# A change to a kernel

A Trainium2 kernel in raw Bass. Each change is traced through the code before it is run; then its result is given, and at the end why.

## The inputs

From the reference program:

~~~python
kernel_name = 'mk_conv_preact_d2_conv_nchw256_r4_df77d2'
~~~

The reference program's inputs, by name, type and shape:

~~~text
x: float32 [8, 64, 16, 16]
L0_conv_in_proj_w: float32 [324, 64]
L0_conv_conv_w: float32 [128, 4]
L0_conv_conv_b: float32 [128]
L0_conv_dt_bias: float32 [4]
L0_conv_A_log: float32 [4]
L0_conv_D: float32 [4]
L0_conv_norm_w: float32 [64]
L0_conv_out_proj_w: float32 [64, 128]
L0_conv_se_w1: float32 [16, 64]
L0_conv_se_b1: float32 [16]
L0_conv_se_w2: float32 [64, 16]
L0_conv_se_b2: float32 [64]
L1_conv_bn1_g: float32 [64]
L1_conv_bn1_b: float32 [64]
L1_conv_bn1_m: float32 [64]
L1_conv_bn1_v: float32 [64]
L1_conv_conv1_w: float32 [64, 64, 3, 3]
L1_conv_bn2_g: float32 [64]
L1_conv_bn2_b: float32 [64]
L1_conv_bn2_m: float32 [64]
L1_conv_bn2_v: float32 [64]
L1_conv_conv2_w: float32 [64, 64, 3, 3]
L1_conv_threshold: float32 [1]
~~~

## The kernel

This version passes the check below. Parts that the changes do not touch are left out, as marked.

~~~python
from contextlib import ExitStack
import numpy as np
import concourse.bass as bass
from concourse import mybir
ALU = mybir.AluOpType
ACT = mybir.ActivationFunctionType
AX = mybir.AxisListType
F32 = mybir.dt.float32
BF16 = mybir.dt.bfloat16
P = 128
BATCH, CH, SIDE = 8, 64, 16
TOK = SIDE * SIDE
HALF_B = BATCH // 2
COLS = HALF_B * TOK
BANK = 512
HEADS, HDIM, NST, TAPS = 4, 16, 32, 4
CHUNK = 64
TILES = BATCH * TOK // P
IH = TILES * HEADS
PSIDE = SIDE + 2
W33 = 9 * CH
PARTS = 3
GRP = 16
GROUPS = IH // GRP
SELK = 2 * PARTS * GRP
EPS = 1e-5
MAGIC = 1.5 * 2.0 ** 23
LEVELS = 255.0
_z = (1 + np.cos(np.pi * (np.arange(64) + 0.5) / 64)) / 18
_s = np.sqrt(_z)
SERIES = [float(c) for c in np.polyfit(_z, np.arctanh(_s) / _s, 4)]
V_CBX, V_CBB, V_CBC = 4, 9, 14
V_D, V_NW = 15, 16
# ... lines 34 to 36 left out
V_TH = 27
V_DTB, V_ALOG = 28, 32
V_PAIR = 36
V_N = 36 + P
K_ID, K_HALF, K_ROW, K_DELTA, K_SEL = 0, 128, 320, 384, 448
K_N = 480
L_1, L_2, L_3, L_N = 0, 64, 96, 128
A_XS, A_B, A_C, A_Z, A_DT = 0, 64, 96, 128, 192
A_TAP = 128
A_N = 208
B_Z0, B_X0, B_O1, B_O2, B_F1, B_F2 = 0, 64, 128, 192, 256, 288
B_N = 416
UP = TAPS - 1 + TOK
def build(nc, x, wa, cw, wb, vec, cst, c1n, c1t, c2t, out):
    with ExitStack() as ctx:
        def sb(name, shape, dt=F32):
            return ctx.enter_context(nc.sbuf_tensor(name, shape, dt))
        def sem(name):
            return ctx.enter_context(nc.semaphore(name))
# ... lines 56 to 64 left out
        pair = vc[:, V_PAIR:V_PAIR + P]
        half_ones = cs[:, K_HALF:K_HALF + P]
        one_row = cs[0:1, K_HALF:K_HALF + CH]
        cw_sb = sb("cw_sb", [1, TAPS * A_TAP])
# ... lines 69 to 96 left out
        after = sb("after", [P, P])
# ... lines 98 to 158 left out
        sc = sb("sc", [P, 64])
        bnp = sb("bnp", [P, 8])
        ps = ctx.enter_context(nc.psum_tensor("ps", [P, 8, BANK], F32))
        XS, BC, DTB, STAT, WARM, CWB = (0, 1), (2, 3), 4, 7, 6, 0
        LXB, SPREAD, GB, ZB, XTB, BTB = (0, 1), (5, 6), (2, 3), (2, 3), (0, 1), 4
        HB, YI, YA, SSQ, RB, PO = 4, (5, 6), ((0, 1), (2, 3)), (0, 2), ((1, 3), (0, 2)), (4, 7, 5, 6)
        SE, OSUM, CONV = (0, 1), (1, 3), (2, 5)
        ROUNDS = (slice(0, 4, 2), slice(1, 4, 2))
# ... lines 167 to 185 left out
        silu_z, z0_silu, gated0 = sem("silu_z"), sem("z0_silu"), sem("gated0")
        g_half, g_ready, g_sb, m_ready = (sem(n) for n in ("g_half", "g_ready", "g_sb", "m_ready"))
        dt_wide, prefix_sums, lxb_ready, yd_zero, yd_ready, ydx_ready = (
            sem(n) for n in ("dt_wide", "prefix_sums", "lxb_ready", "yd_zero", "yd_ready", "ydx_ready"))
# ... lines 190 to 198 left out
        onep_ready, res_ready, relu1, h1_ready, conv1, relu2, h2_ready, conv2, o_done = (
            sem(n) for n in ("onep_ready", "res_ready", "relu1", "h1_ready", "conv1", "relu2", "h2_ready", "conv2", "o_done"))
        a4_ready, aw_ready, mxr_ready, norm_ready, hard_ready, w_mm, w_copy, w_pool, w_act = (sem(n) for n in ("a4_ready", "aw_ready", "mxr_ready", "norm_ready", "hard_ready", "w_mm", "w_copy", "w_pool", "w_act"))
        std_ready, w_norm, w_int, wq_ready, bn_ready, norm_w_ready, abs_sum, act_sum, w_stats, bn1_ready = (
            sem(n) for n in ("std_ready", "w_norm", "w_int", "wq_ready", "bn_ready", "norm_w_ready", "abs_sum", "act_sum", "w_stats", "bn1_ready"))
        block = ctx.enter_context(nc.Block())
        tiles = [(j, b, k) for j in range(2) for b in range(2) for k in range(2)]
        def tile(j, b, k, h=0):
            return 8 * j + 4 * b + 2 * k + h
        def wide(ap, n):
            return ap.unsqueeze(2).broadcast_to([ap.shape[0], ap.shape[1], n])
        @block.sync
        def _(sp):
            sp.dma_start(x_sb[:, 0:2, :], x[:, 0:2, :]).then_inc(ld_x0, 16)
            sp.dma_start(vc[:, :], vec).then_inc(ld_vec, 16)
            sp.dma_start(wa_sb[:, :], wa).then_inc(ld_wa, 16)
            sp.dma_start(w2t[:, :], c2t).then_inc(ld_w2t, 16)
            sp.dma_start(w1t[:, :], c1t).then_inc(ld_w1t, 16)
            sp.wait_ge(o_done, 1)
            sp.dma_start(out[:, ROUNDS[0], :], o_sb[:, ROUNDS[0], :]).then_inc(st_out, 16)
            for m, b in enumerate((1, 3)):
                sp.wait_ge(o_done, m + 2)
                sp.dma_start(out[:, b, :], o_sb[:, b, :]).then_inc(st_out, 16)
            sp.wait_ge(st_out, 48)
        @block.tensor
        def _(pe):
            mul = nc.tensor.matmul
            def pair_stats(bank, col, turn):
                o = ps[:, bank, col:col + 2 * HALF_B].rearrange("p (b e) -> p b e", e=2)
                pe.wait_ge(mv_ready, turn)
                mul(o, pair, mv[:, :, :], start=True, stop=False)
                pe.wait_ge(msq_ready, turn)
                mul(o[:, :, 1], pair, msq[:, :], start=False, stop=True).then_inc(gm_ready, 1)
            def keep_warm(count, bank=WARM):
                for _ in range(count):
                    mul(ps[:, bank, :], zbf[:, 0:P], zbf[:, :], start=True, stop=True)
            pe.wait_ge(zero_bf, 1)
            keep_warm(13)
            pe.wait_ge(ld_vec, 16)
            pair_stats(STAT, 0, 1)
            pe.wait_ge(ld_cw, 16)
            pe.wait_ge(ones_ready, 1)
            mul(ps[:, CWB, :], onesq[0:1, :], cw_sb[:, :], start=True, stop=True).then_inc(cw_ready, 1)
            mul(ps[:, DTB, 0:IH].rearrange("p (i h) -> p i h", h=HEADS), onesq[0:1, :],
                vc[0:1, V_DTB:V_DTB + HEADS].unsqueeze(1).broadcast_to([1, TILES, HEADS]), start=True, stop=False)
            keep_warm(6)
            pe.wait_ge(ld_wa, 16)
            for j in range(2):
# ... lines 247 to 258 left out
            def half(p):
                return slice(CH * p, CH * p + CH)
            pe.wait_ge(zero_u, 1)
            pe.wait_ge(tap_ready, 1)
            def state_projection(at, bank_col):
                for k in range(TAPS):
                    for h, j, p in halves:
                        for b in range(2):
                            q = 32 * (2 * p + b)
                            last = mul(ps[q:q + 32, BC[j], bank_col:bank_col + TOK], wtap[half(h), k, at:at + 32],
                                       u[half(h), 2 * j + b, k:k + TOK], start=(k == 0), stop=(k == TAPS - 1),
                                       tile_position=(CH * h, q))
                return last
            def x_projection(k):
                for h, j, p in halves:
                    last = mul(ps[half(p), XS[j], :], wtap[half(h), k, A_XS:A_XS + CH], u[half(h), 2 * j:2 * j + 2, k:k + TOK],
                               start=(k == 0), stop=(k == TAPS - 1), tile_position=(CH * h, CH * p))
                return last
# ... lines 277 to 280 left out
            pe.wait_ge(ld_cst, 16)
            nc.tensor.transpose(ps[0:1, STAT, 8:8 + CH], aw[0:CH, 1:2], ident[0:CH, 0:CH])
            mul(ps[:, STAT, 0:1], pair, aw[:, 0:1], start=True, stop=True).then_inc(w_mm, 1)
            state_projection(A_C, TOK).then_inc(c_proj, 1)
            pe.wait_ge(dt_arg, 1)
# ... lines 286 to 292 left out
            mul(pairs[:, 1], after2[:, :], by_k[:, :, 0, :], start=True, stop=False)
            mul(pairs[:, 1], half_ones[:, 0:1].broadcast_to([P, P]), by_k[:, :, 1, :], start=False, stop=True).then_inc(sums_ready, 1)
            def prefix(j, *ts):
                for t in ts:
                    at = HEADS * (8 * j + 2 * t)
                    last = mul(ps[:, LXB[j], P * t:P * t + P], dtw[:, at:at + 8, :].rearrange("p i d -> p (i d)"), upto[:, :],
                               start=True, stop=True)
                return last
# ... lines 301 to 311 left out
            def spread_rows(g):
                if g >= 2:
                    pe.wait_ge(scanned, g - 1)
                j, i4 = divmod(g, 4)
                o = ps[:, SPREAD[g % 2], :].rearrange("p (b h t) -> p b h t", b=2, t=CHUNK)
                for head in range(HEADS):
                    last = mul(o[:, :, head, :], sel[:, HEADS * i4 + head, :], rows3[:, 2 * j:2 * j + 2, :], start=True, stop=True)
                last.then_inc(spread, 1)
            def inner_products(p, b):
                s = slice(64 * p + 32 * b, 64 * p + 32 * b + 32)
                for j in range(2):
                    for c in range(4):
                        k, c2 = divmod(c, 2)
                        t = slice(CHUNK * c, CHUNK * c + CHUNK)
                        col = CHUNK * (4 * j + 2 * k + p)
                        last = mul(ps[half(c2), GB[b], col:col + CHUNK], bc[s, j, t], csilu[s, j, t],
                                   start=True, stop=True, tile_position=(s.start, CH * c2))
                last.then_inc(g_half if p == 0 else g_ready, 1)
            def x_to_tokens(j):
                pe.wait_ge(x_silu, j + 1)
                for b in range(2):
                    for k in range(2):
                        col = P * (2 * b + k)
                        last = nc.tensor.transpose(ps[:, XTB[j], col:col + P], xc[:, 2 * j + b, P * k:P * k + P], ident)
                last.then_inc(xt_ready, 1)
            def gate(bank, at, done):
                for h, j, p in halves:
                    last = mul(ps[half(p), bank[j], :], at[half(h), :], u[half(h), 2 * j:2 * j + 2, TAPS - 1:UP], start=True, stop=True,
                               tile_position=(CH * h, CH * p))
                last.then_inc(done, 1)
            pe.wait_ge(rows_sb, 1)
            spread_rows(0)
            spread_rows(1)
            pe.wait_ge(lxb_ready, 2)
            x_projection(0)
            spread_rows(2)
            x_projection(1)
            spread_rows(3)
            x_projection(2)
            spread_rows(4)
            x_projection(3).then_inc(xs_proj, 1)
            spread_rows(5)
            spread_rows(6)
            pe.wait_ge(mxr_ready, 1)
            mul(ps[0:CH, STAT, 80:81], one_row, mxr[:, :], start=True, stop=True)
            mul(ps[CH:P, STAT, 80:81], one_row, mxr[:, :], start=True, stop=True).then_inc(w_mm, 1)
            pe.wait_ge(b_silu, 1)
            pe.wait_ge(c_silu, 1)
            pe.wait_ge(ld_wb, 16)
            gate(ZB, wb_sb[:, B_Z0:B_Z0 + CH], z0_proj)
            spread_rows(7)
            pe.wait_ge(x_silu, 2)
            x_to_tokens(0)
            x_to_tokens(1)
            for j in range(2):
                for k in range(2):
                    last = nc.tensor.transpose(ps[:, BTB, P * (2 * j + k):P * (2 * j + k) + P], bc[:, j, P * k:P * k + P], ident)
            last.then_inc(bt_ready, 1)
            pe.wait_ge(z0_silu, 2)
            for b in range(2):
                inner_products(0, b)
            for b in range(2):
                pe.wait_ge(g_half, b + 1)
                inner_products(1, b)
            pe.wait_ge(w_pool, 1)
            pe.wait_ge(w_stats, 2)
            mul(ps[:, STAT, 96:99], half_ones, sc[:, 8:11], start=True, stop=True).then_inc(w_mm, 1)
            pe.wait_ge(g_sb, 2)
            gate(ZB, wb_sb[:, B_X0:B_X0 + CH], x0_proj)
            pe.wait_ge(scanned, 8)
            gate(SPREAD, wa_sb[:, A_Z:A_Z + CH], z_proj)
            pe.wait_ge(bt_sb, 1)
            pe.wait_ge(x2_ready, 6)
            for j in range(2):
                for q in range(4):
                    p, b = divmod(q, 2)
                    o = ps[32 * q:32 * q + 32, HB, :].rearrange("p (c j e) -> p c j e", j=2, e=CH)[:, :, j, :]
                    for c in (1, 2):
                        mul(o[:, c], bt[:, 2 * j, q, :], x2b[:, c - 1, 2 * j + b, p, :], start=(j == 0 and c == 1), stop=False)
            for j in range(2):
                for q in range(4):
                    p, b = divmod(q, 2)
                    o = ps[32 * q:32 * q + 32, HB, :].rearrange("p (c j e) -> p c j e", j=2, e=CH)[:, :, j, :]
                    for c in (0, 2):
                        k = c // 2
                        last = mul(o[:, c], bt[0:CH, 2 * j + k, q, :], x2a[:, tile(j, b, k, p), :, :], start=False,
                                   stop=(j == 1 and c == 2), tile_position=(0, 32 * q))
            last.then_inc(s_ready, 1)
            def inside(j, b):
                for c2 in range(2):
                    s = half(c2)
                    for k in range(2):
                        for e in range(2):
                            for p in range(2):
                                for pr in range(2):
                                    q0 = 64 * p + 32 * pr
                                    i, head = tile(j, b, k, p), 2 * pr + e
                                    col = CHUNK * (2 * b + k)
                                    last = mul(ps[q0:q0 + 32, YA[j][c2], col:col + CHUNK], xdz[s, i, head, :, :], mm[s, i, head, :],
                                               start=(b, k, e) == (0, 0, 0), stop=(b, k, e) == (1, 1, 1), tile_position=(64 * c2, q0))
                return last
            pe.wait_ge(w_pool, 2)
            mul(ps[:, STAT, 112:114], half_ones, sc[:, 16:18], start=True, stop=True).then_inc(w_mm, 1)
            pe.wait_ge(h_ready, 1)
            pe.wait_ge(silu_z, 2)
            for j in range(2):
                for p in range(2):
                    for b in range(2):
                        q = 2 * p + b
                        s = slice(32 * q, 32 * q + 32)
                        for c in range(1, 4):
                            col = CHUNK * (4 * j + c)
                            last = mul(ps[half(p), YI[b], col:col + CHUNK], hc[s, c - 1, j, :],
                                       csilu[s, j, CHUNK * c:CHUNK * c + CHUNK], start=True, stop=True, tile_position=(32 * q, 64 * p))
                last.then_inc(yi_ready, 1)
            def gated_share(j):
                for b in range(2):
                    for p in range(2):
                        h = p ^ j
                        at = BANK * j + TOK * b
                        mul(ps[half(h), PO[2 * j + b], 0:TOK], wb_sb[half(p), B_O1:B_O1 + CH], g0[half(p), at:at + TOK],
                            start=True, stop=False, tile_position=(CH * p, CH * h))
            def squares(j):
                pe.wait_ge(yg_ready, j + 1)
                mul(ps[:, SSQ[j], 0:8], onesq[0:1, :], epsc[:, :], start=True, stop=False)
                pe.wait_ge(ysq_ready, j + 1)
                for t in range(4):
                    at = slice(BANK * j + P * t, BANK * j + P * t + P)
                    last = mul(ps[:, SSQ[j], 2 * t:2 * t + 2], ysq[:, at], cs[:, K_HALF + CH * j:K_HALF + CH * j + P:CH], start=False, stop=(t == 3))
                last.then_inc(ssq_ready, 1)
            def widen(j, b):
                for k in range(2):
                    for p in range(2):
                        i = tile(j, b, k, p ^ j)
                        last = mul(ps[half(p), RB[j][b], P * k:P * k + P], rr[:, i:i + 1].broadcast_to([P, CH]), ident, start=True, stop=True)
                last.then_inc(rr_wide, 1)
            def project(j, b):
                pe.wait_ge(yn_ready, 2 * j + b + 1)
                for p in range(2):
                    h = p ^ j
                    at = BANK * j + TOK * b
                    last = mul(ps[half(h), PO[2 * j + b], 0:TOK], wo2[half(p), :], yn[half(p), at:at + TOK],
                               start=False, stop=True, tile_position=(CH * p, CH * h))
                last.then_inc(o_ready, 1)
            def out_sums(j):
                for p in range(2):
                    h = p ^ j
                    mul(ps[half(h), OSUM[j], 16:18], wb_sb[half(p), B_O1:B_O1 + CH], g0s[half(p), 2 * j:2 * j + 2],
                        start=True, stop=False, tile_position=(CH * p, CH * h))
                    last = mul(ps[half(h), OSUM[j], 16:18], wo2[half(p), :], ysum[half(p), 2 * j:2 * j + 2],
                               start=False, stop=True, tile_position=(CH * p, CH * h))
                last.then_inc(osum_ready, 1)
            pe.wait_ge(xd_ready, 4)
            pe.wait_ge(m_ready, 1)
            inside(0, 0)
            pe.wait_ge(m_ready, 2)
            inside(0, 1).then_inc(ya_ready, 1)
            pe.wait_ge(gated0, 4)
            pe.wait_ge(w_copy, 4)
            gated_share(0)
            pe.wait_ge(m_ready, 3)
            inside(1, 0)
            pe.wait_ge(m_ready, 4)
            inside(1, 1).then_inc(ya_ready, 1)
            pe.wait_ge(zero_eps, 1)
            squares(0)
            pe.wait_ge(ydx_ready, 2)
            gated_share(1)
            keep_warm(2, YA[0][1])
            squares(1)
            pe.wait_ge(rr_ready, 1)
            widen(0, 0)
            widen(0, 1)
            pe.wait_ge(norm_w_ready, 1)
            project(0, 0)
            pe.wait_ge(rr_ready, 2)
            widen(1, 0)
            widen(1, 1)
            project(0, 1)
            project(1, 0)
            pe.wait_ge(gated0, 4)
            pe.wait_ge(yn_ready, 4)
            project(1, 1)
            out_sums(0)
            out_sums(1)
            pe.wait_ge(s4_ready, 1)
            mul(ps[0:32, SE[1], 0:4], wb_sb[:, B_F1:B_F1 + 32], s4[:, :], start=True, stop=True).then_inc(f1_ready, 1)
            sums2 = ps[:, SE[0], 24:24 + 2 * HALF_B].rearrange("p (b e) -> p b e", e=2)
            mul(sums2, pair, mv[:, :, :], start=True, stop=False)
            mul(sums2[:, :, 1], pair, msq[:, :], start=False, stop=False)
            pe.wait_ge(f1_sb, 1)
            mul(ps[:, SE[1], 4:8], wb_sb[0:32, B_F2:B_F2 + P], f1[:, :], start=True, stop=True).then_inc(f2_ready, 1)
            keep_warm(4, CONV[0])
            pe.wait_ge(mom_ready, 4)
            mul(sums2, pair, mom[:, :, :], start=False, stop=True).then_inc(gm_ready, 1)
            keep_warm(16, CONV[0])
            def conv(turn, wk, src):
                for tap in range(9):
                    dy, dx = divmod(tap, 3)
                    for far in range(2):
                        b = turn + 2 * far
                        for row in (0, CH):
                            col = CH - row if far else row
                            last = mul(ps[col:col + CH, CONV[turn] + far, 0:TOK], wk[row:row + CH, tap, :],
                                       src[row:row + CH, b, dy:dy + SIDE, dx:dx + SIDE], start=(tap == 0), stop=(tap == 8),
                                       tile_position=(row, col))
                return last
            pe.wait_ge(wq_ready, 1)
            for turn in range(2):
                pe.wait_ge(h1_ready, turn + 1)
                conv(turn, wk1, h1).then_inc(conv1, 1)
            pe.wait_ge(wq_ready, 2)
            for turn in range(2):
                pe.wait_ge(h2_ready, turn + 1)
                conv(turn, wk2, h2).then_inc(conv2, 1)
        @block.scalar
        def _(act):
            go = nc.scalar.activation
            act.dma_start(x_sb[:, 2:4, :], x[:, 2:4, :]).then_inc(ld_x1, 16)
            act.dma_start(cw_sb[:, :], cw).then_inc(ld_cw, 16)
            act.dma_start(w1n[:, :], c1n).then_inc(ld_w1n, 16)
            act.dma_start(cs[:, :], cst).then_inc(ld_cst, 16)
            act.dma_start(wb_sb[:, :], wb).then_inc(ld_wb, 16)
            act.wait_ge(ld_vec, 16)
            go(aexp[:, :], vc[:, V_ALOG:V_ALOG + HEADS], ACT.Exp).then_inc(a_ready, 1)
            act.wait_ge(ld_w1n, 16)
            go(wjunk[:, :], w1n[:, :], ACT.Abs, accum_out=aw[:, 0:1]).then_inc(abs_sum, 1)
            act.wait_ge(abs_sum, 1)
            go(wjunk[:, :], w1n[:, :], ACT.Copy, accum_out=wsum[:, 0:1]).then_inc(act_sum, 1)
            act.wait_ge(nbias_ready, 1)
            act.wait_ge(zero_u, 1)
            for b in (1, 3):
                go(u[:, b, TAPS - 1:UP], x_sb[:, b, :], ACT.Identity, scale=rstd[:, b:b + 1], bias=nbias[:, b:b + 1]).then_inc(u_act, 1)
            def spread_of(c, w):
                act.wait_ge(act_sum, 3 * c + 1)
                go(wmv[:, c, 0:1], wsum[:, c:c + 1], ACT.Copy, scale=1.0 / W33).then_inc(act_sum, 1)
                go(wsum[:, 2 + c:3 + c], wsum[:, c:c + 1], ACT.Copy, scale=-1.0 / (W33 * W33 ** 0.5)).then_inc(act_sum, 1)
                act.wait_ge(act_sum, 3 * c + 3)
                go(wjunk[:, :], w[:, :], ACT.Square, scale=1.0 / W33 ** 0.5, bias=wsum[:, 2 + c:3 + c],
                   accum_out=wmv[:, c, 1:2]).then_inc(w_stats, 1)
            act.wait_ge(dt_proj, 1)
            go(dta[:, :], ps[:, DTB, 0:IH], ACT.Abs).then_inc(dt_neg, 1)
            act.wait_ge(dt_neg, 1)
            go(dtb[:, :], dta[:, :], ACT.Exp, scale=-1.0).then_inc(dt_exp, 1)
            spread_of(0, w1n)
            act.wait_ge(w_stats, 1)
            act.wait_ge(ld_w2t, 16)
            go(wjunk[:, :], w2t[:, :], ACT.Copy, accum_out=wsum[:, 1:2]).then_inc(act_sum, 1)
            act.wait_ge(act_sum, 4)
            act.wait_ge(zero_dam, 1)
            act.wait_ge(dt_ready, 1)
            for c2 in range(2):
                s = slice(64 * c2, 64 * c2 + 64)
                go(dam[s, IH * c2:IH * c2 + IH], dtp[s, :], ACT.Exp, scale=-1.0).then_inc(da_ready, 1)
            act.wait_ge(sums_ready, 1)
            go(lx[:, :], ps[:, DTB, CHUNK:CHUNK + L_N], ACT.Exp, scale=-1.0).then_inc(lx_ready, 1)
            act.wait_ge(w_mm, 1)
            go(sc[:, 0:1], ps[:, STAT, 0:1], ACT.Copy, scale=1.0 / W33)
            go(mxs[:, :], ps[0:1, STAT, 8:8 + CH], ACT.Copy).then_inc(w_copy, 1)
            for j in range(2):
                act.wait_ge(prefix_sums, j + 1)
                go(lxb[:, BANK * j:BANK * j + BANK], ps[:, LXB[j], :], ACT.Exp, scale=-1.0).then_inc(lxb_ready, 1)
            spread_of(1, w2t)
            act.wait_ge(b_proj, 1)
            go(bc[:, :, :], ps[:, BC[0]:BC[0] + 2, 0:TOK], ACT.Silu, bias=vc[:, V_CBB:V_CBB + 1]).then_inc(b_silu, 1)
            act.wait_ge(c_proj, 1)
            go(csilu[:, :, :], ps[:, BC[0]:BC[0] + 2, TOK:2 * TOK], ACT.Silu, bias=vc[:, V_CBC:V_CBC + 1]).then_inc(c_silu, 1)
            act.wait_ge(xs_proj, 1)
            for j in range(2):
                go(xc[:, 2 * j:2 * j + 2, :], ps[:, XS[j], :].rearrange("p (b t) -> p b t", b=2), ACT.Silu,
                   bias=vc[:, V_CBX:V_CBX + 1]).then_inc(x_silu, 1)
            act.wait_ge(w_mm, 2)
            go(sc[:, 1:2], ps[:, STAT, 80:81], ACT.Copy).then_inc(w_copy, 1)
            act.wait_ge(z0_proj, 1)
            for j in range(2):
                go(sg0[:, BANK * j:BANK * j + BANK], ps[:, ZB[j], :], ACT.Silu).then_inc(z0_silu, 1)
            act.wait_ge(bt_ready, 1)
            go(bt[:, :, :, :].rearrange("p c q n -> p (c q n)"), ps[:, BTB, :], ACT.Copy).then_inc(bt_sb, 1)
            g_by_b = gsb[:, :, :].rearrange("p (j b i) t -> p b j (i t)", j=2, b=2)
            for b in range(2):
                act.wait_ge(g_ready, b + 1)
                go(g_by_b[:, b], ps[:, GB[b], :].rearrange("p (j c) -> p j c", j=2), ACT.Copy).then_inc(g_sb, 1)
            act.wait_ge(w_mm, 3)
            go(sc[:, 12:15], ps[:, STAT, 96:99], ACT.Copy).then_inc(w_copy, 1)
            act.wait_ge(z_proj, 1)
            for j in range(2):
                go(sz[:, BANK * j:BANK * j + BANK], ps[:, SPREAD[j], :], ACT.Silu).then_inc(silu_z, 1)
            act.wait_ge(s_ready, 1)
            go(hc[:, :, :, :].rearrange("p c j e -> p (c j e)"), ps[:, HB, 0:6 * CH], ACT.Copy).then_inc(h_ready, 1)
            go(preload[:, :], vc[:, V_V1:V_V1 + 1], ACT.Abs_reciprocal_sqrt)
            act.wait_ge(w_mm, 4)
            go(sc[:, 18:20], ps[:, STAT, 112:114], ACT.Copy).then_inc(w_copy, 1)
            def squared(j):
                act.wait_ge(yg_ready, j + 1)
                go(ysq[:, BANK * j:BANK * j + BANK], yg[:, BANK * j:BANK * j + BANK], ACT.Square).then_inc(ysq_ready, 1)
            def first_root(j):
                act.wait_ge(ssq_ready, j + 1)
                go(r0[:, 8 * j:8 * j + 8], ps[:, SSQ[j], 0:8], ACT.Abs_reciprocal_sqrt, scale=1.0 / CH).then_inc(r0_ready, 1)
            def out_square(b):
                act.wait_ge(o_ready, b + 1)
                if b % 2 == 1:
                    act.wait_ge(oxs_ready, b)
                go(junk_a[:, :], ps[:, PO[b], 0:TOK], ACT.Square,
                   accum_out=osq[:, b:b + 1]).then_inc(osq_ready, 1)
                act.wait_ge(osq_ready, b + 1)
            def scaled_weights(c, w, ld):
                act.wait_ge(ld, 16)
                go(w[:, :], w[:, :], ACT.Relu, scale=sc[:, 40 + c:41 + c], bias=sc[:, 44 + c:45 + c]).then_inc(w_norm, 1)
            squared(0)
            first_root(0)
            act.wait_ge(std_ready, 1)
            scaled_weights(0, w1t, ld_w1t)
            squared(1)
            first_root(1)
            scaled_weights(1, w2t, ld_w2t)
            go(preload[:, :], vc[:, V_V1:V_V1 + 1], ACT.Sigmoid)
            act.wait_ge(w_pool, 1)
            go(sc[:, 26:27], sc[:, 24:25], ACT.Sigmoid, scale=-1.0).then_inc(w_act, 1)
            out_square(0)
            out_square(1)
            out_square(2)
            act.wait_ge(f1_ready, 1)
            go(f1[:, :], ps[0:32, SE[1], 0:4], ACT.Relu, scale=1.0 / TOK, bias=vc[0:32, V_SB1:V_SB1 + 1]).then_inc(f1_sb, 1)
            out_square(3)
            act.wait_ge(f2_ready, 1)
            go(sg[:, :], ps[:, SE[1], 4:8], ACT.Sigmoid, bias=vc[:, V_SB2:V_SB2 + 1]).then_inc(sg_ready, 1)
            act.wait_ge(a4_ready, 2)
            for b in (2, 3):
                go(qa[:, b, :], x1[:, b, :], ACT.Relu, scale=a4[:, b:b + 1], bias=b4[:, b:b + 1]).then_inc(relu1, 1)
            def residual_term(b):
                go(res[:, b, :], x1[:, b, :], ACT.Identity, scale=onep[:, b:b + 1], bias=nbias[:, b:b + 1]).then_inc(res_ready, 1)
            act.wait_ge(onep_ready, 1)
            act.wait_ge(nbias_ready, 2)
            act.wait_ge(x1_ready, 4)
            residual_term(0)
            residual_term(2)
            act.wait_ge(bn_ready, 1)
            for turn in range(2):
                act.wait_ge(conv1, turn + 1)
                go(qc[:, turn, :], ps[:, CONV[turn], 0:TOK], ACT.Relu, scale=bnp[:, 2:3], bias=bnp[:, 3:4]).then_inc(relu2, 1)
            residual_term(1)
            residual_term(3)
        @block.vector
        def _(dve):
            n = [0]
            def seal(ins):
                n[0] += 1
                ins.then_inc(dve_step, 1)
                dve.wait_ge(dve_step, n[0])
            vec_ = nc.vector
            ts, tt, stt = vec_.tensor_scalar, vec_.tensor_tensor, vec_.scalar_tensor_tensor
            def channel_stats(turn):
                for b in range(HALF_B):
                    last = vec_.bn_aggr(mv[:, b, :], st[:, b, :])
                last.then_inc(mv_ready, 1)
                dve.wait_ge(mv_ready, turn)
                tt(msq[:, :], mv[:, :, 0], mv[:, :, 0], ALU.mult).then_inc(msq_ready, 1)
            def group_stats(bank, col, turn):
                g = ps[:, bank, col:col + 2 * HALF_B].rearrange("p (b e) -> p b e", e=2)
                dve.wait_ge(gm_ready, turn)
                seal(vec_.tensor_copy(gmean[:, :], g[:, :, 0]))
                seal(stt(gvar[:, :], gmean[:, :], -1.0, gmean[:, :], ALU.mult, ALU.mult))
                stt(gvar[:, :], g[:, :, 1], EPS, gvar[:, :], ALU.add, ALU.add).then_inc(var_ready, 1)
            def negative_bias(turn):
                dve.wait_ge(rstd_ready, turn)
                stt(nbias[:, :], gmean[:, :], -1.0, rstd[:, :], ALU.mult, ALU.mult).then_inc(nbias_ready, 1)
            vec_.memset(u[:, :, 0:TAPS - 1], 0.0).then_inc(zero_u, 1)
            vec_.memset(zbf[:, :], 0.0).then_inc(zero_bf, 1)
            for m, ld in enumerate((ld_x0, ld_x1)):
                dve.wait_ge(ld, 16)
                for b in (2 * m, 2 * m + 1):
                    last = vec_.bn_stats(st[:, b, :], x_sb[:, b, :])
            seal(last)
            channel_stats(1)
            group_stats(STAT, 0, 1)
            negative_bias(1)
            dve.wait_ge(nbias_ready, 1)
            dve.wait_ge(zero_u, 1)
            for b in (0, 2):
                ts(u[:, b, TAPS - 1:UP], x_sb[:, b, :], rstd[:, b:b + 1], nbias[:, b:b + 1], ALU.mult, ALU.add).then_inc(u_dve, 1)
            dve.wait_ge(ld_wa, 16)
            dve.wait_ge(cw_ready, 1)
            tt(wtap[:, :, :], ps[:, CWB, :].rearrange("p (k c) -> p k c", k=TAPS),
               wa_sb[:, 0:A_TAP].unsqueeze(1).broadcast_to([P, TAPS, A_TAP]), ALU.mult).then_inc(tap_ready, 1)
            dve.wait_ge(ld_w1n, 16)
            vec_.tensor_reduce(aw[:, 1:2], w1n[:, :], AX.X, ALU.max, apply_absolute_value=True).then_inc(aw_ready, 1)
            dve.wait_ge(dt_neg, 1)
            ts(dtx[:, :], ps[:, DTB, 0:IH], 0.0, None, ALU.max).then_inc(dt_arg, 1)
            dve.wait_ge(dt_exp, 1)
            seal(ts(dtz[:, :], dtb[:, :], 2.0, None, ALU.add))
            seal(vec_.reciprocal(dtz[:, :], dtz[:, :]))
            seal(tt(dta[:, :], dtb[:, :], dtz[:, :], ALU.mult))
            seal(tt(dtz[:, :], dta[:, :], dta[:, :], ALU.mult))
            seal(ts(dtp[:, :], dtz[:, :], SERIES[0], None, ALU.mult))
            for c in SERIES[1:-1]:
# ... lines 707 to 735 left out
            def products(g):
                dve.wait_ge(spread, g + 1)
                dst = ell[:, g // 4, g % 4, :, :, :].rearrange("p b h t -> p (b h t)")
                vec_.tensor_tensor_scan(dst, ps[:, SPREAD[g % 2], :], delta[:, :], 0.0, ALU.mult, ALU.add).then_inc(scanned, 1)
# ... lines 740 to 744 left out
            products(7)
            dve.wait_ge(lx_ready, 1)
            tt(dl1[0:CH, :], dt[0:CH, :], lx[0:CH, L_1:L_1 + IH], ALU.mult)
            dt_k0 = dt[:, :].rearrange("p (m k e) -> p m k e", k=2, e=8)[:, :, 0, :]
            tt(dl23[:, :, :, :], dt_k0.unsqueeze(1).broadcast_to([P, 2, 4, 8]),
               lx[:, L_2:L_N].rearrange("p (z m e) -> p z m e", z=2, e=8), ALU.mult).then_inc(dl_ready, 1)
            dt_v = dt[:, :].rearrange("p (i r e) -> p i r e", r=2, e=2)
            xdz_v = xdz[:, :, :, :, :].rearrange("p i (r e) a d -> p i r e a d", e=2)
            def dt_x(j):
                dve.wait_ge(xt_ready, j + 1)
                src = ps[:, XTB[j], :].rearrange("p (i r e d) -> p i r e d", r=2, e=2, d=HDIM)
                for e in range(2):
                    i8 = slice(8 * j, 8 * j + 8)
                    tt(xdz_v[:, i8, :, e, e, :], src[:, :, :, e, :],
                       dt_v[:, i8, :, e].unsqueeze(3).broadcast_to([P, 8, 2, HDIM]), ALU.mult).then_inc(xd_ready, 1)
            def x_to_end(j):
                x_t = ps[:, XTB[j], :].rearrange("p (b k e d) -> p b k e d", b=2, k=2, d=HDIM)
                tt(x2a[:, 8 * j:8 * j + 8, :, :].rearrange("p i e d -> p (i e) d"),
                   ps[0:CH, XTB[j], :].rearrange("p (e d) -> p e d", d=HDIM),
                   wide(dl1[0:CH, 32 * j:32 * j + 32], HDIM), ALU.mult).then_inc(x2_ready, 1)
                for z in range(2):
                    tt(x2b[:, z, 2 * j:2 * j + 2, :, :].rearrange("p b h (e d) -> p b (h e) d", d=HDIM), x_t[:, :, 0],
                       dl23[:, z, 2 * j:2 * j + 2, :].unsqueeze(3).broadcast_to([P, 2, 8, HDIM]), ALU.mult).then_inc(x2_ready, 1)
            dve.wait_ge(zero_xdz, 1)
            dve.wait_ge(dl_ready, 1)
            for j in range(2):
                dt_x(j)
                x_to_end(j)
            def blocks(j, b):
                i4 = slice(8 * j + 4 * b, 8 * j + 4 * b + 4)
                g = gsb[:, i4, :].unsqueeze(2).broadcast_to([P, 4, HEADS, CHUNK])
                tt(mm[:, i4, :, :], ell[:, j, :, b, :, :], g, ALU.mult).then_inc(m_ready, 1)
            def decayed(j):
                at = slice(BANK * j, BANK * j + BANK)
                later = lambda ap: ap.rearrange("p (b t) -> p b t", b=2)[:, :, CHUNK:TOK]
                dve.wait_ge(yi_ready, 2)
                tt(later(yd[:, at]), ps[:, YI[0]:YI[0] + 2, TOK * j + CHUNK:TOK * j + TOK], later(lxb[:, at]), ALU.mult).then_inc(yd_ready, 1)
                dve.wait_ge(yd_ready, j + 1)
                stt(ydx[:, at], xc[:, 2 * j:2 * j + 2, :].rearrange("p b t -> p (b t)"), vc[:, V_D:V_D + 1], yd[:, at],
                    ALU.mult, ALU.add).then_inc(ydx_ready, 1)
            def gated_y(j):
                at = slice(BANK * j, BANK * j + BANK)
                dve.wait_ge(ya_ready, j + 1)
                dve.wait_ge(ydx_ready, j + 1)
                by_chunk = "p (m c t) -> p m c t"
                a0 = YA[j][0]
                seal(tt(y1[:, at].rearrange(by_chunk, c=2, t=CHUNK),
                        ps[:, a0:a0 + 2, 0:4 * CHUNK].rearrange("p c (m t) -> p m c t", t=CHUNK),
                        ydx[:, at].rearrange(by_chunk, c=2, t=CHUNK), ALU.add))
                tt(yg[:, at], y1[:, at], sz[:, at], ALU.mult).then_inc(yg_ready, 1)
            def integer_weights(c, w, wk):
                dve.wait_ge(w_norm, c + 1)
                seal(ts(w[:, :], w[:, :], LEVELS, MAGIC, ALU.min, ALU.add))
                ts(wk[:, :, :].rearrange("p a c -> p (a c)"), w[:, :], MAGIC, LEVELS / 2, ALU.subtract, ALU.subtract).then_inc(wq_ready, 1)
            def gate_product(b):
                at = slice(TOK * b, TOK * b + TOK)
                dve.wait_ge(x0_proj, 1)
                dve.wait_ge(z0_silu, 2)
                stt(g0[:, at], ps[:, ZB[b // 2], TOK * (b % 2):TOK * (b % 2) + TOK], 1.0, sg0[:, at], ALU.mult, ALU.mult,
                    accum_out=g0s[:, b:b + 1]).then_inc(gated0, 1)
            def root(j):
                at = slice(8 * j, 8 * j + 8)
                dve.wait_ge(r0_ready, j + 1)
                seal(stt(rt[:, at], ps[:, SSQ[j], 0:8], -0.5 / CH, r0[:, at], ALU.mult, ALU.mult))
                seal(tt(rt[:, at], rt[:, at], r0[:, at], ALU.mult))
                stt(rr[:, at], rt[:, at], 1.5, r0[:, at], ALU.add, ALU.mult).then_inc(rr_ready, 1)
            def normalize(j, b):
                at = slice(BANK * j + TOK * b, BANK * j + TOK * b + TOK)
                dve.wait_ge(rr_wide, 2 * j + b + 1)
                stt(yn[:, at], ps[:, RB[j][b], 0:TOK], 1.0, yg[:, at], ALU.mult, ALU.mult,
                    accum_out=ysum[:, 2 * j + b:2 * j + b + 1]).then_inc(yn_ready, 1)
            def out_times_x(turn, b):
                dve.wait_ge(o_ready, b + 1)
                if b % 2 == 0:
                    dve.wait_ge(osq_ready, b + 1)
                stt(junk_v[:, :], ps[:, PO[b], 0:TOK], 1.0, x_sb[:, b, :], ALU.mult, ALU.mult,
                    accum_out=oxs[:, b:b + 1]).then_inc(oxs_ready, 1)
                dve.wait_ge(oxs_ready, turn + 1)
            dve.wait_ge(g_sb, 2)
            blocks(0, 0)
            blocks(0, 1)
            blocks(1, 0)
            for b in range(HALF_B):
                gate_product(b)
            dve.wait_ge(yd_zero, 1)
            dve.wait_ge(lxb_ready, 2)
            dve.wait_ge(scanned, 8)
            decayed(0)
            dve.wait_ge(silu_z, 2)
            gated_y(0)
            blocks(1, 1)
            decayed(1)
            gated_y(1)
            root(0)
            integer_weights(0, w1t, wk1)
            root(1)
            normalize(0, 0)
            normalize(0, 1)
            normalize(1, 0)
            normalize(1, 1)
            out_times_x(0, 1)
            out_times_x(1, 0)
            dve.wait_ge(osum_ready, 2)
            vec_.tensor_copy(s4[:, :].rearrange("p (j b) -> p j b", j=2), ps[:, OSUM[0]:OSUM[1] + 1:OSUM[1] - OSUM[0], 16:18]).then_inc(s4_ready, 1)
            out_times_x(2, 3)
            out_times_x(3, 2)
            def residual(b):
                stt(x1[:, b, :], ps[:, PO[b], 0:TOK], sg[:, b:b + 1], x_sb[:, b, :],
                    ALU.mult, ALU.add).then_inc(x1_ready, 1)
            dve.wait_ge(s4_ready, 1)
            dve.wait_ge(sg_ready, 1)
            stt(mom[:, :, 0], s4[:, :], 1.0 / TOK, sg[:, :], ALU.mult, ALU.mult).then_inc(mom_ready, 1)
            dve.wait_ge(osq_ready, 4)
            stt(mt[:, :], osq[:, :], 0.5, sg[:, :], ALU.mult, ALU.mult).then_inc(mom_ready, 1)
            dve.wait_ge(mom_ready, 2)
            tt(mt[:, :], mt[:, :], oxs[:, :], ALU.add).then_inc(mom_ready, 1)
            dve.wait_ge(mom_ready, 3)
            stt(mom[:, :, 1], mt[:, :], 2.0 / TOK, sg[:, :], ALU.mult, ALU.mult).then_inc(mom_ready, 1)
            residual(0)
            group_stats(SE[0], 24, 2)
            for b in (2, 1, 3):
                residual(b)
            negative_bias(2)
            dve.wait_ge(bn1_ready, 1)
            ts(a4[:, :], rstd[:, :], bnp[:, 0:1], None, ALU.mult).then_inc(a4_ready, 1)
            dve.wait_ge(nbias_ready, 2)
            ts(b4[:, :], nbias[:, :], bnp[:, 0:1], bnp[:, 1:2], ALU.mult, ALU.add).then_inc(a4_ready, 1)
            dve.wait_ge(a4_ready, 2)
            dve.wait_ge(zero_conv, 1)
            dve.wait_ge(x1_ready, 4)
            def bn_affine(b):
                return ts(qa[:, b, :], x1[:, b, :], a4[:, b:b + 1], b4[:, b:b + 1], ALU.mult, ALU.add)
            def clip(bs):
                return ts(qb[:, bs, :], qa[:, bs, :], 0.0, LEVELS, ALU.max, ALU.min)
            def round_off(bs):
                ts(h1[:, bs, 1:1 + SIDE, 1:1 + SIDE], qb[:, bs, :].rearrange("p b (y x) -> p b y x", x=SIDE), MAGIC, MAGIC,
                   ALU.add, ALU.subtract).then_inc(h1_ready, 1)
            bn_affine(0)
            seal(bn_affine(1))
            for turn, bs in enumerate(ROUNDS):
                dve.wait_ge(relu1, turn + 1)
                seal(clip(bs))
                round_off(bs)
                if turn == 0:
                    ts(onep[:, :], rstd[:, :], 1.0, None, ALU.add).then_inc(onep_ready, 1)
            integer_weights(1, w2t, wk2)
            dve.wait_ge(bn_ready, 1)
            for turn, bs in enumerate(ROUNDS):
                dve.wait_ge(conv1, turn + 1)
                seal(ts(qc[:, turn + 2, :], ps[:, CONV[turn] + 1, 0:TOK], bnp[:, 2:3], bnp[:, 3:4], ALU.mult, ALU.add))
                dve.wait_ge(relu2, turn + 1)
                seal(ts(qb[:, bs, :], qc[:, bs, :], 0.0, LEVELS, ALU.max, ALU.min))
                ts(h2[:, bs, 1:1 + SIDE, 1:1 + SIDE], qb[:, bs, :].rearrange("p b (y x) -> p b y x", x=SIDE), MAGIC, MAGIC,
                   ALU.add, ALU.subtract).then_inc(h2_ready, 1)
            dve.wait_ge(res_ready, 2)
            dve.wait_ge(conv2, 1)
            stt(o_sb[:, ROUNDS[0], :], ps[:, CONV[0]:CONV[0] + 2, 0:TOK], 2.0 / (LEVELS * LEVELS), res[:, ROUNDS[0], :],
                ALU.mult, ALU.add).then_inc(o_done, 1)
            dve.wait_ge(res_ready, 4)
            dve.wait_ge(conv2, 2)
            for far in range(2):
                stt(o_sb[:, 1 + 2 * far, :], ps[:, CONV[1] + far, 0:TOK], 2.0 / (LEVELS * LEVELS), res[:, 1 + 2 * far, :],
                    ALU.mult, ALU.add).then_inc(o_done, 1)
        @block.gpsimd
        def _(pool):
            n = [0]
            def seal(ins):
                n[0] += 1
                ins.then_inc(pool_step, 1)
                pool.wait_ge(pool_step, n[0])
            gp = nc.gpsimd
            gp.memset(onesq[:, :], 1.0).then_inc(ones_ready, 1)
            pool.wait_ge(ones_ready, 1)
# ... lines 918 to 933 left out
            pool.wait_ge(ld_cst, 16)
            gp.affine_select(upto[:, :], half_ones, [[1, P]], ALU.is_ge, 0.0, base=0, channel_multiplier=-1)
            gp.affine_select(after[:, :], half_ones, [[-1, P]], ALU.is_gt, 0.0, base=0, channel_multiplier=1)
            gp.affine_select(after2[:, :], onesq[:, :], [[-1, P]], ALU.is_gt, 0.0, base=0, channel_multiplier=1).then_inc(masks_ready, 1)
            pool.wait_ge(masks_ready, 1)
# ... lines 939 to 973 left out
            pool.wait_ge(hard_ready, 1)
            gp.tensor_scalar(sc[:, 9:11], wmv[:, :, 0], sc[:, 8:9], None, ALU.mult).then_inc(w_pool, 1)
            pool.wait_ge(w_pool, 1)
            pool.wait_ge(w_copy, 3)
            seal(gp.tensor_tensor(sc[:, 15:16], sc[:, 12:13], sc[:, 34:35], ALU.pow))
# ... lines 979 to 982 left out
            seal(gp.tensor_scalar(sc[:, 6:8], sc[:, 6:8], float(W33), None, ALU.mult))
            gp.tensor_scalar(sc[:, 16:18], sc[:, 6:8], sc[:, 8:9], None, ALU.mult).then_inc(w_pool, 1)
            pool.wait_ge(w_pool, 2)
            seal(gp.tensor_scalar(sc[:, 36:37], sc[:, 12:13], float(W33), -1.0, ALU.mult, ALU.add))
            seal(gp.tensor_tensor(sc[:, 36:37], sc[:, 36:37], sc[:, 34:35], ALU.pow))
# ... lines 988 to 1007 left out
def constants():
    c = np.zeros((P, K_N), np.float32)
    r = np.arange(P)
    c[:, K_ID:K_ID + P] = np.eye(P)
    c[:, K_HALF:K_HALF + P] = r[:, None] // 64 == r[None] // 64
    c[:, K_HALF + P:K_HALF + P + CH] = r[:, None] < 64
    t = np.arange(CHUNK)
    c[:, K_ROW:K_ROW + CHUNK] = (r[:, None] % 64 == t) & (t > 0)
    c[:, K_DELTA:K_DELTA + CHUNK] = r[:, None] % 64 == t
    k, m = np.arange(SELK), np.arange(2 * GRP)
    c[0:SELK, K_SEL:K_SEL + 2 * GRP] = (k[:, None] % GRP == m // 2) & (k[:, None] // (PARTS * GRP) == m % 2)
    return c
def twice(w):
    k, n = w.shape
    o = np.zeros((2, k, 2, n), w.dtype)
    o[0, :, 0] = w
    o[1, :, 1] = w
    return o.reshape(2 * k, 2 * n)
def kernel(x, L0_conv_in_proj_w, L0_conv_conv_w, L0_conv_conv_b, L0_conv_dt_bias, L0_conv_A_log, L0_conv_D, L0_conv_norm_w,
# ... lines 1027 to 1053 left out
    for col, s, rep in ((V_CBX, slice(0, 64), 2), (V_CBB, slice(64, 96), 4), (V_CBC, slice(96, 128), 4)):
        vec[:, col] = np.tile(cb[s], rep)
    vec[:, V_D] = np.tile(np.repeat(np.asarray(L0_conv_D), HDIM), 2)
    for col, a in ((V_NW, L0_conv_norm_w), (V_G1, L1_conv_bn1_g), (V_B1, L1_conv_bn1_b), (V_M1, L1_conv_bn1_m),
                   (V_V1, L1_conv_bn1_v), (V_G2, L1_conv_bn2_g), (V_B2, L1_conv_bn2_b), (V_M2, L1_conv_bn2_m),
                   (V_V2, L1_conv_bn2_v), (V_SB2, L0_conv_se_b2)):
        vec[:, col] = np.tile(np.asarray(a), 2)
    vec[0:32, V_SB1] = np.tile(np.asarray(L0_conv_se_b1), 2)
# ... lines 1062 to 1067 left out
    arrays = {
        "x_in": np.asarray(x).reshape(2, HALF_B, CH, TOK).transpose(0, 2, 1, 3).reshape(P, HALF_B, TOK),
        "wa_in": wa, "cw_in": cw.T.reshape(1, TAPS * A_TAP), "wb_in": wb, "vec_in": vec, "cst_in": constants(),
        "c1n_in": np.tile(w1.reshape(CH, W33), (2, 1)),
        "c1t_in": np.tile(w1.transpose(1, 2, 3, 0).reshape(CH, W33), (2, 1)),
        "c2t_in": np.tile(w2.transpose(1, 2, 3, 0).reshape(CH, W33), (2, 1)),
# ... lines 1074 to 1076 left out
    args = [nc.dram_tensor(k, a.shape, F32, kind="ExternalInput").ap() for k, a in arrays.items()]
    out = nc.dram_tensor("out", (P, HALF_B, TOK), F32, kind="ExternalOutput").ap()
# ... lines 1079 to 1082 left out
~~~

## The check

Each version is built for the chip and then run in the instruction-level simulator with its race detector on. The run must end, and the outputs must be finite and agree with the reference within bounds. A version can fail by a data race, a semaphore race, a deadlock, NaN or inf, wrong values, a read of memory that it has not written, or a refusal by the build. The simulator fills memory that was never written with NaN and refuses most reads of bytes that still belong to an earlier tile.

## Change 1, to the kernel above

~~~diff
--- before.py
+++ after.py
@@ -410,8 +410,6 @@
                                     last = mul(ps[q0:q0 + 32, YA[j][c2], col:col + CHUNK], xdz[s, i, head, :, :], mm[s, i, head, :],
                                                start=(b, k, e) == (0, 0, 0), stop=(b, k, e) == (1, 1, 1), tile_position=(64 * c2, q0))
                 return last
-            pe.wait_ge(w_pool, 2)
-            mul(ps[:, STAT, 112:114], half_ones, sc[:, 16:18], start=True, stop=True).then_inc(w_mm, 1)
             pe.wait_ge(h_ready, 1)
             pe.wait_ge(silu_z, 2)
             for j in range(2):
@@ -466,18 +464,19 @@
             inside(0, 0)
             pe.wait_ge(m_ready, 2)
             inside(0, 1).then_inc(ya_ready, 1)
+            pe.wait_ge(w_pool, 2)
+            mul(ps[:, STAT, 112:114], half_ones, sc[:, 16:18], start=True, stop=True).then_inc(w_mm, 1)
             pe.wait_ge(gated0, 4)
+            pe.wait_ge(m_ready, 3)
+            inside(1, 0)
             pe.wait_ge(w_copy, 4)
             gated_share(0)
-            pe.wait_ge(m_ready, 3)
-            inside(1, 0)
             pe.wait_ge(m_ready, 4)
             inside(1, 1).then_inc(ya_ready, 1)
             pe.wait_ge(zero_eps, 1)
             squares(0)
             pe.wait_ge(ydx_ready, 2)
             gated_share(1)
-            keep_warm(2, YA[0][1])
             squares(1)
             pe.wait_ge(rr_ready, 1)
             widen(0, 0)
@@ -619,9 +618,9 @@
                 go(w[:, :], w[:, :], ACT.Relu, scale=sc[:, 40 + c:41 + c], bias=sc[:, 44 + c:45 + c]).then_inc(w_norm, 1)
             squared(0)
             first_root(0)
+            squared(1)
             act.wait_ge(std_ready, 1)
             scaled_weights(0, w1t, ld_w1t)
-            squared(1)
             first_root(1)
             scaled_weights(1, w2t, ld_w2t)
             go(preload[:, :], vc[:, V_V1:V_V1 + 1], ACT.Sigmoid)
@@ -824,6 +823,7 @@
             blocks(0, 0)
             blocks(0, 1)
             blocks(1, 0)
+            blocks(1, 1)
             for b in range(HALF_B):
                 gate_product(b)
             dve.wait_ge(yd_zero, 1)
@@ -832,7 +832,6 @@
             decayed(0)
             dve.wait_ge(silu_z, 2)
             gated_y(0)
-            blocks(1, 1)
             decayed(1)
             gated_y(1)
             root(0)
~~~

### Trace

1. The diff, hunk by hunk.
 - PE: the `w_pool, 2` wait and the matmul into `ps[:, STAT, 112:114]` (bank 7, `w_mm` 4) leave the place before the `yi` loop.
 - PE: that pair lands after `inside(0, 1)`. `inside(1, 0)` (banks 2, 3) now precedes `w_copy, 4` and `gated_share(0)` (banks 4, 7). `keep_warm(2, YA[0][1])` (bank 1) goes.
 - ACT: `squared(1)` moves ahead of the `std_ready` wait and `scaled_weights(0, ...)`.
 - DVE: `blocks(1, 1)` (`mm` rows 12:16, `m_ready` 4) moves from after `gated_y(0)` to before the gate products.

2. Does the STAT matmul lose protection at its new place? `sc[:, 16:18]` comes from Pool with `w_pool` 2, still waited. Pool passes `pool.wait_ge(w_copy, 3)` before that, so ACT's bank 7 read of 96:99 is over. ACT's next read, `sc[:, 18:20]`, waits `w_mm` 4, and PE's next bank 7 write is `gated_share(0)` with `PO[1]` = 7, behind `w_copy, 4`. Both directions are ordered. The pages say matmuls complete in program order, which keeps the `w_mm` counts 1 to 4 in sequence.

3. Did the removed `w_pool, 2` wait also cover the `yi` loop? That loop reads `hc` (`h_ready, 1`) and `csilu` (`c_silu, 1` earlier), and writes banks 5, 6, last read by the `sz` activations (`silu_z, 2`). Its own waits suffice. `inside(0, 0)` needs `xdz` (`xd_ready, 4`, and DVE itself waited `zero_xdz`) and `mm` (`m_ready`). Banks 0, 1 were last read by `dt_x` and `x_to_end`, covered by `xd_ready, 4` and `x2_ready, 6`.

4. `inside(1, 0)` before `gated_share(0)`: banks 2, 3 held the x0 gate, read by DVE's `gate_product`. `pe.wait_ge(gated0, 4)` still stands above `inside(1, 0)`, and all four products have then finished reading. Does the interposed `gated_share(0)` break the open accumulation in banks 2, 3? The start flags clear bits only in the bank written; `gated_share` uses banks 4 and 7. The open accumulation survives and `inside(1, 1)` goes on with it in its own columns. Bank 4 was read by ACT's `hc` copy, closed by `h_ready`. Different row tiles sharing a bank: `inside` gives each `c2` its own bank, as before.

5. DVE: `blocks(1, 1)` early. It reads `gsb[:, 12:16]` after `dve.wait_ge(g_sb, 2)`, and both ACT halves are counted there. It reads `ell[:, 1, :, 1]`, written by scans g = 4..7 on DVE, and now it sits before `dve.wait_ge(scanned, 8)`. Is the read stale? After `products(7)` comes the `dl_ready` producer, and `dve.wait_ge(dl_ready, 1)` follows. DVE is strict FIFO, so that completion puts the scans behind it; several long operations also lie between. `m_ready` still counts (0,0), (0,1), (1,0), (1,1), matching PE's 1 to 4. Rows 12:16 of `mm` are disjoint from rows PE is reading for other blocks.

6. `m_ready, 4` used to imply that `gated_y(0)` was done with banks 0, 1. Now it does not. Next PE write there: `squares(0)`, bank 0, whose first line is `pe.wait_ge(yg_ready, j + 1)` = 1, incremented after the sealed `y1` read. That gap is covered. `squares(1)` (bank 2) waits `yg_ready` 2 likewise.

7. Removed `keep_warm` on bank 1: the next writer is `widen(0, 0)`, with `start=True` over both halves and columns 0:256, exactly what `normalize` reads. No reader depended on those zeros. Its order against `gated_y(0)` was `yg_ready` 1, which precedes `widen` too.

8. Cycle check. DVE: four blocks, gate products, `decayed(0)` (`yi_ready` 2), `gated_y(0)` (`ya_ready` 1). PE reaches `ya_ready` 1 with `m_ready` 2 only. PE then needs `w_pool` 2 (Pool, on `w_copy` 3 from ACT, on `w_mm` 3 issued earlier), `gated0` 4, `m_ready` 3, `w_copy` 4 (ACT on `w_mm` 4, just issued), `m_ready` 4. All lie upstream. `squares(0)` wants `ysq_ready` 1, which ACT gives after `w_copy` 4.

9. ACT: `squared(1)` waits `yg_ready` 2. DVE's `gated_y(1)` precedes `root(0)` and `integer_weights(0, ...)`, so it never needs `w_norm`; it needs `ya_ready` 2, and PE has that before `squares(0)`. `first_root(0)` needs `ssq_ready` 1, before any wait on the second half. No loop forms. `ysq` halves are disjoint, and `r0_ready` order holds. Pool's `std_ready` lines are left out; moving an ACT square ahead of that wait adds no printed dependence on them.

10. Weighing: no race, cycle or lost value followed. The riskiest new access is `inside(1, 0)` and `squares(0)` reusing banks DVE reads, closed by `pe.wait_ge(gated0, 4)` and the `yg_ready` wait inside `squares`. The forecast is a pass, with slight doubt for the unseen Pool lines.

Verdict before the run: it passes the check (chance of passing: 92 in 100).

### Result

The version passed the check. It also gave the right result on a Trainium2 chip.

## Why change 1 passed

A near version failed with a data race:

~~~text
PsumBankConflict: PSUM bank conflict (core 0): PE WRITE(ps) and the earlier DVE READ(ps) both use PSUM bank 2, partitions 0-31, and nothing orders them: the earlier instruction is DVE instruction #68 and engine PE is only synchronized with DVE instructions through #65.
[cut]
~~~

From that version to this one:

~~~diff
--- before.py
+++ after.py
@@ -467,7 +467,7 @@
             pe.wait_ge(w_pool, 2)
             mul(ps[:, STAT, 112:114], half_ones, sc[:, 16:18], start=True, stop=True).then_inc(w_mm, 1)
+            pe.wait_ge(gated0, 4)
             pe.wait_ge(m_ready, 3)
             inside(1, 0)
-            pe.wait_ge(gated0, 4)
             pe.wait_ge(w_copy, 4)
             gated_share(0)
~~~

The easiest place to break was `inside(1, 0)`, now ahead of `gated_share(0)`. It writes `YA[1]`, banks 2 and 3. The x0 gate result lies in those banks (`ZB` is also `(2, 3)`), and DVE reads it in `gate_product`. `pe.wait_ge(gated0, 4)` stands above `inside(1, 0)`, so all four reads are done before the first write.

`m_ready, 3` cannot do that job: DVE gives it at `blocks(1, 0)`, before any gate product.

The near version has the `gated0` wait below `inside(1, 0)`. Its message reports a PE write against a DVE read in bank 2, partitions 0-31, with PE synchronised only through #65 while the read is #68. Likely #65 is `blocks(1, 0)`, followed by `blocks(1, 1)`, `gate_product(0)` and `gate_product(1)`, the last reading bank 2 as #68. The message does not name the source lines.

The rule that different engines on one bank and quadrant must be ordered comes from the message and agrees with the Trainium skill's PSUM page. The chip run of this version was right; the near version on a chip is not run.

The trace in hindsight. Step 4 decided it: it names banks 2 and 3, the DVE reader, and the wait "still stands above `inside(1, 0)`", which is the line the near version has moved. Step 9 leans partly on left-out Pool lines around `std_ready`, and says so; the pass settles in the simulator that the early `squared(1)` makes no cycle there. Step 6 holds on recount: `squares(0)` writes bank 0 only after `yg_ready` 1, and `squares(1)` bank 2 only after `yg_ready` 2.

To carry over. When a matmul group is moved earlier on PE into PSUM banks another engine still reads, check that the wait counting that engine's last read stays above it; a semaphore raised by an earlier instruction of the same reader does not cover the read.
